# Moving the first attention group's operand preparation (V copies, Q/K split, constant fills) into the QKV tile loop

A Trainium2 kernel in raw Bass, reviewed for correctness before it was run.

## The reference

~~~python
import numpy as np
import jax
import jax.numpy as jnp
def _softmax(x, axis=-1):
    return jax.nn.softmax(x, axis=axis)
def _gelu(x):
    return jax.nn.gelu(x, approximate=True)
def _silu(x):
    return jax.nn.silu(x)
def _sigmoid(x):
    return jax.nn.sigmoid(x)
def _layernorm(x, axis=-1, eps=1e-05):
    m = jnp.mean(x, axis=axis, keepdims=True)
    v = jnp.var(x, axis=axis, keepdims=True)
    return (x - m) / jnp.sqrt(v + eps)
def _scatter_add(tgt, idx, src, axis=0):
    return tgt.at[idx].add(src)
def _segment_sum(src, seg, n):
    return jax.ops.segment_sum(src, seg, n)
kernel_name = 'mk_cond_seq_d2_seqx_r4_937145'
def setup_inputs(seed: int=0):
    np.random.seed(seed)
    _w = jnp.asarray
    def _rec_inputs():
        import jax
        import jax.numpy as jnp
        _rk = jax.random.key(seed)
        x = -0.0003482 + 1 * jax.random.normal(jax.random.fold_in(_rk, 1), (2, 1024, 288), jnp.float32)
        _lenS = 1024 - jax.random.randint(jax.random.fold_in(_rk, 7), (2,), 0, max(1, 1024 // 4) + 1, jnp.int32)
        _lenS2 = 1024 - jax.random.randint(jax.random.fold_in(_rk, 8), (2,), 0, max(1, 1024 // 4) + 1, jnp.int32)
        cond_1152 = 0.00257642 + 1.0011 * jax.random.normal(jax.random.fold_in(_rk, 11), (2, 288), jnp.float32)
        return (x, cond_1152)
    x, cond_1152 = _rec_inputs()
    def _L0_cond_setup():
        import jax, jax.numpy as jnp
        import numpy as np
        from jax.scipy.linalg import expm
        N, D, COND_DIM = (288, 64, 288)
        B, T = (16, 256)
        def _rotation(cond, W, b):
            v = jax.nn.silu(cond) @ W.T + b
            iu, ju = jnp.triu_indices(D, k=1)
            A = jnp.zeros((cond.shape[0], D, D), dtype=v.dtype)
            A = A.at[:, iu, ju].set(v).at[:, ju, iu].set(-v)
            return expm(A)
        key = jax.random.key(seed)
        k1, k2, k3, k4, k5 = jax.random.split(key, 5)
        x = jax.random.normal(k1, (B, T, N), dtype=jnp.float32)
        cond = jax.random.normal(k2, (B, COND_DIM), dtype=jnp.float32)
        P = jax.random.normal(k3, (N, D), dtype=jnp.float32)
        n_skew = D * (D - 1) // 2
        bound = 1.0 / np.sqrt(COND_DIM)
        W = jax.random.uniform(k4, (n_skew, COND_DIM), minval=-bound, maxval=bound, dtype=jnp.float32)
        b = jax.random.uniform(k5, (n_skew,), minval=-bound, maxval=bound, dtype=jnp.float32)
        return {'x': x, 'cond': cond, 'P': P, 'W': W, 'b': b}
    _L0_cond_all = _L0_cond_setup()
    _L0_cond_in = {k: v for k, v in _L0_cond_all.items() if k in ('P', 'W', 'b')}
    del _L0_cond_all
    def _L1_cond_setup():
        import jax, jax.numpy as jnp
        import numpy as np
        H = 288
        NH = 16
        HD = H // NH
        MLP = int(H * 4.0)
        EPS = 1e-06
        def _ln(z, scale=None):
            m = jnp.mean(z, axis=-1, keepdims=True)
            v = jnp.mean(jnp.square(z - m), axis=-1, keepdims=True)
            y = (z - m) * jax.lax.rsqrt(v + EPS)
            if scale is not None:
                y = y * scale
            return y
        key = jax.random.key(seed)
        ks = jax.random.split(key, 16)
        B, N = (16, 256)
        x = jax.random.normal(ks[0], (B, N, H), dtype=jnp.float32)
        c = jax.random.normal(ks[1], (B, H), dtype=jnp.float32)
        def xav(k, fan_in, fan_out):
            lim = np.sqrt(6.0 / (fan_in + fan_out))
            return jax.random.uniform(k, (fan_in, fan_out), jnp.float32, -lim, lim)
        w_mod = 0.02 * jax.random.normal(ks[2], (H, 6 * H), dtype=jnp.float32)
        b_mod = 0.02 * jax.random.normal(ks[3], (6 * H,), dtype=jnp.float32)
        w_qkv = xav(ks[4], H, 3 * H)
        b_qkv = jnp.zeros((3 * H,), jnp.float32)
        g_q = jnp.ones((HD,), jnp.float32)
        g_k = jnp.ones((HD,), jnp.float32)
        w_proj = xav(ks[5], H, H)
        b_proj = jnp.zeros((H,), jnp.float32)
        w1 = xav(ks[6], H, MLP)
        b1 = jnp.zeros((MLP,), jnp.float32)
        w2 = xav(ks[7], MLP, H)
        b2 = jnp.zeros((H,), jnp.float32)
        return dict(x=x, c=c, w_mod=w_mod, b_mod=b_mod, w_qkv=w_qkv, b_qkv=b_qkv, g_q=g_q, g_k=g_k, w_proj=w_proj, b_proj=b_proj, w1=w1, b1=b1, w2=w2, b2=b2)
    _L1_cond_all = _L1_cond_setup()
    _L1_cond_in = {k: v for k, v in _L1_cond_all.items() if k in ('w_mod', 'b_mod', 'w_qkv', 'b_qkv', 'g_q', 'g_k', 'w_proj', 'b_proj', 'w1', 'b1', 'w2', 'b2')}
    del _L1_cond_all
    return {'x': x, 'cond_1152': cond_1152, 'L0_cond_P': _L0_cond_in['P'], 'L0_cond_W': _L0_cond_in['W'], 'L0_cond_b': _L0_cond_in['b'], 'L1_cond_w_mod': _L1_cond_in['w_mod'], 'L1_cond_b_mod': _L1_cond_in['b_mod'], 'L1_cond_w_qkv': _L1_cond_in['w_qkv'], 'L1_cond_b_qkv': _L1_cond_in['b_qkv'], 'L1_cond_g_q': _L1_cond_in['g_q'], 'L1_cond_g_k': _L1_cond_in['g_k'], 'L1_cond_w_proj': _L1_cond_in['w_proj'], 'L1_cond_b_proj': _L1_cond_in['b_proj'], 'L1_cond_w1': _L1_cond_in['w1'], 'L1_cond_b1': _L1_cond_in['b1'], 'L1_cond_w2': _L1_cond_in['w2'], 'L1_cond_b2': _L1_cond_in['b2']}
def reference(x, cond_1152, L0_cond_P, L0_cond_W, L0_cond_b, L1_cond_w_mod, L1_cond_b_mod, L1_cond_w_qkv, L1_cond_b_qkv, L1_cond_g_q, L1_cond_g_k, L1_cond_w_proj, L1_cond_b_proj, L1_cond_w1, L1_cond_b1, L1_cond_w2, L1_cond_b2):
    import jax
    import jax.numpy as jnp
    def _L0_cond_ref(x, cond, P, W, b):
        import jax, jax.numpy as jnp
        import numpy as np
        from jax.scipy.linalg import expm
        N, D, COND_DIM = (288, 64, 288)
        B, T = (16, 256)
        def _rotation(cond, W, b):
            v = jax.nn.silu(cond) @ W.T + b
            iu, ju = jnp.triu_indices(D, k=1)
            A = jnp.zeros((cond.shape[0], D, D), dtype=v.dtype)
            A = A.at[:, iu, ju].set(v).at[:, ju, iu].set(-v)
            return expm(A)
        U, _ = jnp.linalg.qr(P)
        R = _rotation(cond, W, b)
        z = jnp.einsum('btn,nd->btd', x, U)
        z_rot = jnp.einsum('btd,bde->bte', z, R)
        x_rot = x + jnp.einsum('btd,nd->btn', z_rot - z, U)
        return x_rot
    def _L1_cond_ref(x, c, w_mod, b_mod, w_qkv, b_qkv, g_q, g_k, w_proj, b_proj, w1, b1, w2, b2):
        import jax, jax.numpy as jnp
        import numpy as np
        H = 288
        NH = 16
        HD = H // NH
        MLP = int(H * 4.0)
        EPS = 1e-06
        def _ln(z, scale=None):
            m = jnp.mean(z, axis=-1, keepdims=True)
            v = jnp.mean(jnp.square(z - m), axis=-1, keepdims=True)
            y = (z - m) * jax.lax.rsqrt(v + EPS)
            if scale is not None:
                y = y * scale
            return y
        B, N, _ = x.shape
        mod = jax.nn.swish(c) @ w_mod + b_mod
        sh_msa, sc_msa, g_msa, sh_mlp, sc_mlp, g_mlp = jnp.split(mod, 6, axis=1)
        xn = _ln(x) * (1 + sc_msa[:, None, :]) + sh_msa[:, None, :]
        qkv = xn @ w_qkv + b_qkv
        qkv = qkv.reshape(B, N, 3, NH, HD).transpose(2, 0, 3, 1, 4)
        q, k, v = (qkv[0], qkv[1], qkv[2])
        q = _ln(q, g_q)
        k = _ln(k, g_k)
        attn = jax.nn.softmax(jnp.einsum('bhqd,bhkd->bhqk', q, k) * HD ** (-0.5), axis=-1)
        o = jnp.einsum('bhqk,bhkd->bhqd', attn, v)
        o = o.transpose(0, 2, 1, 3).reshape(B, N, H) @ w_proj + b_proj
        x = x + g_msa[:, None, :] * o
        xn2 = _ln(x) * (1 + sc_mlp[:, None, :]) + sh_mlp[:, None, :]
        h = jax.nn.gelu(xn2 @ w1 + b1, approximate=True)
        x = x + g_mlp[:, None, :] * (h @ w2 + b2)
        return x
    x = _L0_cond_ref(x, cond_1152, L0_cond_P, L0_cond_W, L0_cond_b)
    x = _L1_cond_ref(x, cond_1152, L1_cond_w_mod, L1_cond_b_mod, L1_cond_w_qkv, L1_cond_b_qkv, L1_cond_g_q, L1_cond_g_k, L1_cond_w_proj, L1_cond_b_proj, L1_cond_w1, L1_cond_b1, L1_cond_w2, L1_cond_b2)
    return x
_drawn_inputs = setup_inputs
def setup_inputs(seed=0):
    import zlib
    import numpy as np
    out = dict(_drawn_inputs(seed))
    spreads = {'L1_cond_b_qkv': (0.0, 0.395),
     'L1_cond_g_q': (1.0, 0.6),
     'L1_cond_g_k': (1.0, 0.6),
     'L1_cond_b_proj': (0.0, 0.408),
     'L1_cond_b1': (0.0, 0.489),
     'L1_cond_b2': (0.0, 0.412)}
    factors = {'L1_cond_b_mod': 5.236}
    for name, (base, spread) in spreads.items():
        noise = np.random.default_rng([zlib.crc32(name.encode()), seed]).standard_normal(out[name].shape)
        drawn = base * np.exp(spread * noise) if base else spread * noise
        out[name] = jnp.asarray(drawn.astype(out[name].dtype))
    for name, factor in factors.items():
        out[name] = (out[name] * factor).astype(out[name].dtype)
    return out
~~~

## The kernel before

This version passed the check below.

Parts that the change does not touch are left out, as marked.

~~~python
from contextlib import ExitStack
import numpy as np
import concourse.bass as bass
from concourse import mybir
F32 = mybir.dt.float32
F16 = mybir.dt.float16
ALU = mybir.AluOpType
ACT = mybir.ActivationFunctionType
AX = mybir.AxisListType
B, T, H = 2, 1024, 288
D = 64
NH, HD = 16, 18
MLP = 4 * H
P128 = 128
TILES = T // P128
NT = B * TILES
KC = 96
NC = H // KC
HG = 4
GROUPS = B * NH // HG
GW = HG * HD
PARTS = 3
ROWS = 64
HP = HG // 2
PV_LAG = 2
EPS = 1e-6
SCORE_BOUND = 60.0
LAG = 8
SQUARINGS = 8
TAYLOR = 6
ROUNDS = SQUARINGS + TAYLOR
FF = MLP // P128
CH = 256
REM = H - 2 * P128
W_SCALE = 64.0
CHUNKS = B * T // CH
SH_MSA, SC_MSA, G_MSA, SH_MLP, SC_MLP, G_MLP = range(6)
T_AFTER = {9: 0, 12: 1}
O_AFTER = 3
# ... lines 40 to 52 left out
RING_PAIRS, RING_LEN = ring_units()
RING_AT = {p: (kind, n) for pair in RING_PAIRS for kind, n, p in pair}
def build(nc, x, x_t, cond_t, P, P_t, W_fold, b_fold, w_mod, b_mod_cols, b_mod, w_qkv, b_qkv, g_q, g_k,
          w_proj, b_proj, w1, b1_cols, w2, b2, b_mlp_cols, out):
    with ExitStack() as ctx:
        def sb(name, shape, dt=F32):
            return ctx.enter_context(nc.sbuf_tensor(name, shape, dt))
        def sem(name):
            return ctx.enter_context(nc.semaphore(name))
        ps = ctx.enter_context(nc.psum_tensor("ps", [P128, 8, 512], F32))
# ... lines 63 to 95 left out
        Y = arena1[0:D, 7200:7200 + B * H].rearrange("p (b f) -> p b f", b=B)
# ... lines 97 to 178 left out
        X = qk_mem[0:D, 256:768].rearrange("p (s m j) -> p s m j", s=2, m=4)
        FW = qk_mem[0:D, 768:896].rearrange("p (b j) -> p b j", b=B)
# ... lines 181 to 192 left out
        v_dram = nc.dram_tensor("v_scratch", [B, 4, 512], F32).ap()
# ... lines 194 to 244 left out
        def pairs_of(eng, body):
            half = TILES // 2
            for b in range(B):
                with eng.Fori(0, half - 1) as i:
                    body(half * b + i, TILES * b + 2 * i, b, b)
                body(half * (b + 1) - 1, TILES * (b + 1) - 2, b, b + 1 if b + 1 < B else None)
        def tiles_of(eng, step):
            def batches(t):
                return {d: (t + d) // TILES if 0 <= t + d < NT else None for d in range(-1, 3)}
# ... lines 254 to 274 left out
        ROW_TILES = B * NH * TILES
        @block.sync
        def _(sp):
# ... lines 278 to 307 left out
            where_shifted(sp, lambda: sp.wait_ge(row_done, ROW_TILES))
            sp.wait_ge(split_ready, 4 * (GROUPS // 2))
            sp.dma_start(w1_sb[:, 0:2, :], w1[0:2 * P128, :].rearrange("(c p) n -> p c n", p=P128)).then_inc(w1_loaded, 16)
            for g in range(PARTS):
                sp.dma_start(w1_sb[REM * g:REM * g + REM, 2, :], w1[2 * P128:H, :]).then_inc(w1_loaded, 16)
            sp.wait_ge(split_ready, 4 * GROUPS)
            sp.dma_start(w2_sb, w2.rearrange("(m p) n -> p m n", p=P128)).then_inc(w2_loaded, 16)
            out_t = out.rearrange("b (c j p) f -> (b c) p j f", p=P128, j=2)
            with sp.Fori(0, CHUNKS) as c:
                for j in range(2):
                    sp.wait_ge(y_ready[j], c + 1)
                    sp.dma_start(out_t[bass.ds(c, 1), :, j, :].rearrange("c p f -> p (c f)"), y_out[:, j, :]).then_inc(y_stored[j], 16)
            for j in range(2):
                sp.wait_ge(y_stored[j], 16 * CHUNKS)
        @block.gpsimd
        def _(pool):
# ... lines 324 to 345 left out
            for c in range(8):
                if c == 5:
                    diagonal_rsqrt()
                part = elim_mask[:, 8 * c:8 * c + 8, :]
                step(pool.memset(part, -1.0))
                step(select(part, ALU.is_equal, 0.0, -8 * c, [[-1, 8], [0, D]], 1))
                select(part, ALU.is_gt, 0.0, -8 * c, [[-1, 8], [1, D]], 0).then_inc(mask_ready, 1)
                if c == 0:
                    pool.memset(silu[:, :, :], 0.0).then_inc(silu_step, 1)
# ... lines 355 to 386 left out
            pool.wait_ge(foldb_ready, 1)
            for part, mask in ((v_up, fold_up), (v_low, fold_low)):
                pool.tensor_tensor(part, fold_b, mask[:, :].unsqueeze(1).broadcast_to([32, B, D]), ALU.mult).then_inc(vparts_ready, 1)
            pool.wait_ge(row_loaded, 16 * 6)
            pool.tensor_tensor(g_row[:, :], gq_row, gk_row, ALU.mult).then_inc(rows_ready, 1)
            pool.wait_ge(rows_ready, 1)
            pool.tensor_scalar(g_row[:, :], g_row[:, :], float(HD), None, ALU.mult).then_inc(rows_ready, 1)
            for _ in range(4):
                diagonal_rsqrt()
            pool.wait_ge(gate_ready, 4)
            for r in range(2):
                for b in range(B):
                    pool.tensor_tensor(gate_bias[:, r, b, :], gate[:, r, b, :], bo_row[:, r, :], ALU.mult).then_inc(rows_ready, 1)
            def layer_rstd(n, j):
                pool.wait_ge(mv_ready, n + 1)
                pool.tensor_tensor(var_eps[:, 0:1], mean_var[:, 0, 1:2], eps_layer[:, :], ALU.add).then_inc(vareps_ready, 1)
                pool.wait_ge(vareps_ready, n + 1)
                pool.tensor_tensor(rstd[:, 0:1], var_eps[:, 0:1], neg_half[:, 0:1], ALU.pow).then_inc(rstd_ready, 1)
                pool.tensor_copy(x_sb[:, bass.ds(n, 1), :].rearrange("p t f -> p (t f)"), x_cur[:, j, :]).then_inc(xkept, 1)
            pool.wait_ge(flag_ready, 2)
            layer_rstd(0, 0)
            def step_a(n, j, batch):
                if batch[1] is not None:
                    layer_rstd(n + 1, 1 - j)
                pool.wait_ge(qkc_ready, 2 * n + 2)
                wait(pool, qkn_ready, 2 * n)
                pool.tensor_tensor(k_g, qk_c[:, j, 1, :], g_row[:, :], ALU.mult).then_inc(kg_ready, 1)
            tiles_of(pool, step_a)
            pool.memset(v_op[:, :, :, :, HD:HD + 1], 1.0).then_inc(vop_set, 1)
            pool.memset(v_op[:, :, :, :, HD + 1:32], 0.0).then_inc(vop_set, 1)
            pool.memset(qk_split[:, :, :, :, PARTS * HD:ROWS], 0.0).then_inc(vop_set, 1)
            def copy_v(g, par):
                wait(pool, pv_done, 16 * g - 16)
                pool.tensor_copy(v_op[:, par, :, :, 0:HD].rearrange("p t h d -> p (t h) d"),
                                 v_all[:, bass.ds(g, 1), :, :, :].rearrange("p g t h d -> p (g t h) d")).then_inc(vop_ready, 1)
            pool.wait_ge(qkn_ready, 2 * NT)
            pool.wait_ge(qkv_used, NT)
            copy_v(0, 0)
            copy_v(1, 1)
            with pool.Fori(0, GROUPS // 2 - 1) as i:
                copy_v(2 * i + 2, 0)
                copy_v(2 * i + 3, 1)
            def c_inputs(n, j, b):
                t = n - TILES * b
                wait(pool, oT2_psum, n - 1)
                pool.tensor_copy(o_row[:, j, :].rearrange("p (g f) -> p g f", g=4),
                                 o_tok[:, 4 * b:4 * b + 4, bass.ds(t, 1), :].rearrange("p g t f -> p g (t f)")).then_inc(orow_ready, 1)
                wait(pool, x2_ready, n - 1)
                pool.tensor_tensor(x_gb[:, j, :], x_sb[:, bass.ds(n, 1), :].rearrange("p t f -> p (t f)"),
                                   gate_bias[:, 0, b, :], ALU.add).then_inc(xgb_ready, 1)
            def c_rstd(n, j):
                pool.wait_ge(mv2_ready, n + 1)
                pool.tensor_tensor(var_eps[:, j:j + 1], mean_var[:, j, 1:2], eps_layer[:, :], ALU.add).then_inc(vareps2_ready, 1)
                pool.wait_ge(vareps2_ready, n + 1)
                pool.tensor_tensor(rstd[:, j:j + 1], var_eps[:, j:j + 1], neg_half[:, 0:1], ALU.pow).then_inc(rstd2_ready, 1)
            def c_out_residual(c_no, n, j, b):
                wait(pool, y_ready[j], c_no)
                pool.tensor_tensor(x_gb2[:, j, :], x_cur[:, j, :],
                                   gate_bias[:, 1, b, :], ALU.add).then_inc(xgb2_ready[j], 1)
            pool.wait_ge(o_ready, GROUPS)
# ... lines 447 to 462 left out
        def _(act):
# ... lines 464 to 475 left out
            act.wait_ge(const_ready, 1)
            low = ps[0:D, 4, 0:B * 32].rearrange("p (b r) -> p b r", b=B)
            act.activation(lowT[:, :, 32:D], low, ACT.Copy).then_inc(lowT_ready, 1)
            act.activation(neg_lowT, low, ACT.Copy, scale=-1.0).then_inc(lowT_ready, 1)
            act.wait_ge(skew_psum, 1)
            sk = ps[0:D, 3, 0:B * D].rearrange("p (b j) -> p b j", b=B)
# ... lines 482 to 504 left out
            def fill_z(n, j):
                wait(act, rot_ready, n - 1)
                act.activation(z_slot[:, j, :], z0_all[:, bass.ds(n, 1), :].rearrange("p t k -> p (t k)"),
                               ACT.Copy).then_inc(zslot_ready, 1)
            def modulate(n, j, b):
# ... lines 510 to 515 left out
            def head_deviation(n):
                act.wait_ge(ssq_ready, n + 1)
                wait(act, hrstd_ready, n)
                act.activation(head_sd, head_ssq, ACT.Sqrt, bias=eps_head[:, :]).then_inc(hsd_ready, 1)
            act.wait_ge(z0_ready, NT // 2)
            for n in range(2):
                fill_z(n, n)
            act.wait_ge(modcol_ready, 3)
            modulate(0, 0, 0)
            def step_a(n, j, batch):
                if batch[-1] is not None:
                    head_deviation(n - 1)
# ... lines 528 to 533 left out
                act.activation(qk_sq, qk_c[:, j, :, :], ACT.Square).then_inc(sq_ready, 1)
            tiles_of(act, step_a)
            head_deviation(NT - 1)
            def exp_unit(g, u):
                act.wait_ge(s_ready, 32 * g + u + 1)
                wait(act, pv_done, 16 * g + u // 2 - 3)
                act.activation(prob[:, u % 8, :], ps[:, 2 * slot_of(u):2 * slot_of(u) + 2, :].rearrange("p a q -> p (a q)"),
                               ACT.Exp, scale=HD ** -0.5).then_inc(exp_done, 1)
# ... lines 542 to 584 left out
        def _(pe):
            Z, M, N = ps[:, 0, :], ps[:, 1, :], ps[:, 2, :]
# ... lines 587 to 711 left out
            E = X[:, (ROUNDS - 1) % 2, :, :]
# ... lines 713 to 742 left out
            rotate(1, 1, 0)
            def step_a(n, j, batch):
                pe.wait_ge(xT_ready, n + 1)
                wait(pe, qkv_used, n - 1)
                qkv(n, j, 0)
                qkv(n, j, 1)
# ... lines 749 to 752 left out
                qkv(n, j, 2)
            tiles_of(pe, step_a)
            def bank(slot, a):
                return ps[:, 2 * slot + a, :]
            def slot_free(g, p, before, after):
                back = (p - 3) % RING_LEN
                while back not in RING_AT or back < p and (
                        RING_AT[back][0] == "O" and not before or RING_AT[back][0] == "T" and not after):
                    back = (back - 3) % RING_LEN
                kind, n = RING_AT[back]
# ... lines 763 to 765 left out
                elif kind == "T":
                    wait(pe, op_ready, HP * of + HP + n + 1)
                else:
                    wait(pe, o_ready, of)
            def turn_qk(g_next, h, slot):
                pe.wait_ge(split_ready, 4 * g_next + 4)
                for a in range(2):
                    to = bank(slot, a).bitcast(F16)
                    for t in range(TILES):
                        mm = pe.transpose(to[:, P128 * t:P128 * t + P128],
                                          qk_split[:, t, a, 2 * h:2 * h + 2, :].rearrange("p e r -> p (e r)"), ident16[:, :])
                mm.then_inc(t_psum, 1)
            def scores(g, u, par, slot):
                kt, a, h = u // 4, u // 2 % 2, u % 2
                if u < 2:
                    pe.wait_ge(op_ready, HP * g + h + 1)
                for e in range(2):
                    rows = slice(ROWS * e, ROWS * e + ROWS)
                    mm = pe.matmul(bank(slot, e), qk_op[rows, par, 1, h, P128 * kt:P128 * kt + P128],
                                   qk_op[rows, par, 0, h, 512 * a:512 * a + 512], start=True, stop=True,
                                   tile_position=(ROWS * e, 0))
                mm.then_inc(s_ready, 1)
            def weigh_v(g, w, par):
                kt, a = w // 2, w % 2
                pe.wait_ge(exp_done, 32 * g + 2 * w + 2)
                if w < 2:
                    pe.wait_ge(vop_ready, g + 1)
                    wait(pe, oacc_ready, 2 * g + a - 1)
                for h in range(HG):
                    mm = pe.matmul(ps[32 * h:32 * h + 32, 6 + a, :], v_op[:, par, kt, h, :],
                                   prob[:, (2 * w + h // 2) % 8, 512 * (h % 2):512 * (h % 2) + 512], start=(kt == 0), stop=(kt == TILES - 1),
                                   tile_position=(0, 32 * h))
                mm.then_inc(pv_done, 1)
            def turn_o(g, slot):
                pe.wait_ge(oacc_ready, 2 * g + 2)
                for t in range(TILES):
                    mm = pe.transpose(bank(slot, t // 4)[:, P128 * (t % 4):P128 * (t % 4) + P128], o_acc[:, P128 * t:P128 * t + P128],
                                      ident[:, :])
                mm.then_inc(oT_psum, 1)
            def group_b(g, par, before, after):
                for v in range(16):
                    for kind, n, p in RING_PAIRS[v]:
                        if kind == "S":
                            slot_free(g, p, before, after)
                            scores(g, n, par, p % 3)
                        elif kind == "T" and after:
                            slot_free(g, p, before, after)
                            turn_qk(g + 1, n, p % 3)
                        elif kind == "O" and before:
                            slot_free(g, p, before, after)
                            turn_o(g - 1, p % 3)
                        if kind == "S" and n % 2 == 1:
                            if v >= PV_LAG:
                                weigh_v(g, v - PV_LAG, par)
                            elif before:
                                weigh_v(g - 1, 16 - PV_LAG + v, 1 - par)
            pe.wait_ge(vop_set, 3)
            for h in range(HP):
                turn_qk(0, h, h)
            group_b(0, 0, False, True)
            with pe.Fori(0, GROUPS // 2 - 1) as i:
                group_b(2 * i + 1, 1, True, True)
                group_b(2 * i + 2, 0, True, True)
            group_b(GROUPS - 1, 1, True, False)
            for w in range(16 - PV_LAG, 16):
                weigh_v(GROUPS - 1, w, 1)
            pe.wait_ge(exp_done, 32 * GROUPS)
            turn_o(GROUPS - 1, 0)
            pe.wait_ge(o_ready, GROUPS)
            def row_head_pe(g, h, m):
                pe.wait_ge(row_in, 3 * m + 3)
                for a in range(2):
                    for t in range(TILES):
                        mm = pe.transpose(ps[0:HD, 2 * a + t // 4, P128 * (t % 4):P128 * (t % 4) + P128], row_qk[:, a, t, :], ident[:, :])
                mm.then_inc(row_turned, 1)
            def row_tile_pe(g, h, t, n):
                pe.wait_ge(row_q_ready, n + 1)
                for a in range(2):
                    mm = pe.matmul(ps[:, 4 + a, :], row_q, row_ops[:, 1, 512 * a:512 * a + 512], start=True, stop=True)
# ... lines 845 to 866 left out
            def c_turn_x(n):
                pe.wait_ge(xn2_ready, n + 1)
                wait(pe, xT2_ready, n)
                for c in range(2):
                    pe.transpose(ps[:, 2, P128 * c:P128 * c + P128], xn[:, P128 * c:P128 * c + P128], ident[:, :])
                for g in range(PARTS):
                    mm = pe.matmul(ps[REM * g:REM * g + REM, 2, 2 * P128:3 * P128], xn[:, 2 * P128:H], ident[:, :],
                                   start=True, stop=True, tile_position=(0, REM * g))
                mm.then_inc(xT2_psum, 1)
            def c_up(c_no, n0, m):
# ... lines 877 to 880 left out
                for c in range(2):
                    for i, (w, xs) in enumerate(((w1_h, xn2_h), (w1_h, xn2_l), (w1_l, xn2_h))):
                        pe.matmul(to, w[:, c, cols], xs[:, c, :], start=(c == i == 0), stop=False)
                pe.matmul(to, w1_h[0:PARTS * REM, 2, cols], xn2_h[0:PARTS * REM, 2, :], start=False, stop=True).then_inc(h_psum, 1)
            def c_down(c_no, j, ms):
                if ms.start == 0:
                    wait(pe, gated2_ready[j], c_no)
                tokens = slice(P128 * j, P128 * j + P128)
                for m in ms:
                    if j == 0:
                        pe.wait_ge(hl_ready, FF * c_no + m + 1)
                    for i, (h, w) in enumerate(((hid_h, w2_h), (hid_h, w2_l), (hid_l, w2_h))):
                        mm = pe.matmul(ps[:, 6 + j, 0:H], h[:, m, tokens], w[:, m, :],
                                       start=(m == i == 0), stop=(m == FF - 1 and i == 2))
                if ms.stop == FF:
                    mm.then_inc(y_psum, 1)
# ... lines 897 to 925 left out
        def _(dve):
            Z, M, N = ps[:, 0, :], ps[:, 1, :], ps[:, 2, :]
# ... lines 928 to 938 left out
            def z_step(k):
                dve.wait_ge(z_ready, k + 1)
                if k % LAG == LAG - 1:
                    read_diagonal()
                if k % LAG == 0 and k > 0:
                    scale_r(k // LAG - 1)
                if k == D - 1:
# ... lines 946 to 977 left out
            def modulation_columns():
                dve.wait_ge(modT_psum, 2)
                for r, blocks in ((0, 4), (1, 2)):
                    src = ps[0:KC, 7 - r, 0:NC * P128].rearrange("p (c g q) -> p g c q", c=NC, g=4)[:, 0:blocks, :, 0:B]
                    for b in range(B):
                        ins = dve.tensor_tensor(mod_col[:, 4 * r:4 * r + blocks, :, b], src[:, :, :, b],
                                                bm_col[:, 4 * r:4 * r + blocks, :], ALU.add)
                    ins.then_inc(modcol_ready, 1)
# ... lines 986 to 988 left out
            def mlp_columns():
                dve.wait_ge(mlpT_psum, 2)
                for s, (bank, row) in enumerate(((7, 96), (6, 0))):
                    for rows, cs in ((P128, slice(0, 2)), (PARTS * REM, slice(2, 3))):
                        src = ps[0:rows, bank, 0:3 * P128].rearrange("p (c q) -> p c q", c=3)[:, cs, row:row + B]
                        ins = dve.tensor_tensor(mod_mlp[0:rows, s, cs, :], src,
                                                bm_mlp[0:rows, s, cs].unsqueeze(2).broadcast_to([rows, cs.stop - cs.start, B]), ALU.add)
                        ins.then_inc(modmlp_ready, 1)
                dve.wait_ge(modmlp_ready, 4)
                for rows, cs in ((P128, slice(0, 2)), (PARTS * REM, slice(2, 3))):
                    dve.tensor_scalar(mod_mlp[0:rows, 1, cs, :], mod_mlp[0:rows, 1, cs, :], 1.0, None, ALU.add).then_inc(modmlp_ready, 1)
            def gate_rows(r, b):
# ... lines 1001 to 1005 left out
                if it < D:
                    z_step(it)
                if it == D:
                    scale_r(D // LAG - 1)
                if it >= LAG:
                    m_step(it - LAG)
                if it in (17, 19, 21, 23):
                    weight_sum((it - 17) // 2)
                if it == 50:
                    modulation_columns()
                if it == 56:
                    mlp_columns()
                if it in (52, 56, 60, 64):
                    gate_rows((it - 52) // 8, (it - 52) // 4 % 2)
            dve.wait_ge(sign_step, D)
            dve.tensor_tensor_reduce(out=junk[:, :], in0=signs[:, :], in1=ident[0:D, 0:D], scale=-2.0, scalar=0.0,
                                     op0=ALU.mult, op1=ALU.add, accum_out=sign_of[:, :]).then_inc(sign_ready, 1)
            dve.wait_ge(sign_ready, 1)
            dve.tensor_scalar(Winv[:, :], Z[0:D, D:2 * D], diag_rs[:, 0:1], sign_of[:, 0:1], ALU.mult, ALU.mult).then_inc(winv_ready, 1)
            def tile_of(n):
                return x_sb[:, bass.ds(n, 1), :].rearrange("p t f -> p (t f)")
            def rotated(n, j):
                dve.wait_ge(rot_ready, n + 1)
                wait(dve, xkept, n - 1)
                dve.tensor_tensor(x_cur[:, j, :], ps[:, 0, 0:H], tile_of(n), ALU.add).then_inc(xrot_ready, 1)
                dve.wait_ge(xrot_ready, n + 1)
                dve.bn_stats(stats[:, :], x_cur[:, j, :]).then_inc(stats_ready, 1)
            def mean_and_variance():
                dve.bn_aggr(mean_var[:, 0, :], stats[:, :]).then_inc(mv_ready, 1)
            def normalise(n, j):
                dve.wait_ge(rstd_ready, n + 1)
                wait(dve, xT_psum, n)
                dve.tensor_scalar(xn[:, :], x_cur[:, j, :], mean_var[:, 0, 0:1], rstd[:, 0:1], ALU.subtract, ALU.mult).then_inc(xn_ready, 1)
            def bias_qk(n, j, a):
                dve.wait_ge(qkv_psum, 3 * n + a + 1)
                if a == 0:
                    wait(dve, qkn_ready, 2 * n - 2)
                dve.tensor_tensor(qk_c[:, j, a, :], ps[:, 2 + 3 * j + a, 0:H], bias_row[:, H * a:H * a + H], ALU.add).then_inc(qkc_ready, 1)
            def bias_v(n, t, j, b):
                dve.wait_ge(qkv_psum, 3 * n + 3)
                dve.tensor_tensor(v_all[:, 4 * b:4 * b + 4, bass.ds(t, 1), :, :].rearrange("p g t h d -> p g (t h d)"),
                                  ps[:, 4 + 3 * j, 0:H].rearrange("p (g f) -> p g f", g=4),
                                  bias_row[:, 2 * H:3 * H].rearrange("p (g f) -> p g f", g=4), ALU.add).then_inc(qkv_used, 1)
            def square_sums(n):
                dve.wait_ge(sq_ready, n + 1)
                dve.tensor_reduce(head_ssq, qk_sq.rearrange("p a (h d) -> p (a h) d", d=HD), AX.X, ALU.add).then_inc(ssq_ready, 1)
            def head_norms(n, t, j, b):
                dve.wait_ge(hsd_ready, n + 1)
                wait(dve, qkn_ready, 2 * n)
                dve.reciprocal(head_rstd, head_sd).then_inc(hrstd_ready, 1)
                dve.wait_ge(hrstd_ready, n + 1)
                dve.wait_ge(kg_ready, n + 1)
                for a, src in ((0, qk_c[:, j, 0, :]), (1, k_g)):
                    dve.tensor_tensor(qkn[:, 4 * b:4 * b + 4, bass.ds(t, 1), a, :, :].rearrange("p g t h d -> p g (t h) d"),
                                      src.rearrange("p (g h d) -> p g h d", g=4, h=HG),
                                      head_rstd[:, 16 * a:16 * a + 16].rearrange("p (g h) -> p g h", g=4).unsqueeze(3)
                                      .broadcast_to([P128, 4, HG, HD]), ALU.mult).then_inc(qkn_ready, 1)
            dve.wait_ge(rows_ready, 2)
            dve.tensor_tensor(xn[:, :], g_row[:, :], g_row[:, :], ALU.mult).then_inc(g_step, 1)
# ... lines 1065 to 1073 left out
            dve.wait_ge(stats_ready, 1)
            mean_and_variance()
            normalise(0, 0)
            dve.wait_ge(wcen_ready, NC + 1)
            def step_a(n, j, batch):
                before, after = batch[-1], batch[1]
                if after is not None:
                    rotated(n + 1, 1 - j)
                    dve.wait_ge(stats_ready, n + 2)
                if before is not None:
                    bias_v(n - 1, n - 1 - TILES * before, 1 - j, before)
                if after is not None:
                    mean_and_variance()
                if before is not None:
                    square_sums(n - 1)
                bias_qk(n, j, 0)
                if after is not None:
                    normalise(n + 1, 1 - j)
                if before is not None:
                    head_norms(n - 1, n - 1 - TILES * before, 1 - j, before)
                bias_qk(n, j, 1)
            tiles_of(dve, step_a)
            bias_v(NT - 1, TILES - 1, 1, B - 1)
            square_sums(NT - 1)
            head_norms(NT - 1, TILES - 1, 1, B - 1)
            def split_qk(g):
                src = qkn[:, bass.ds(g, 1), :, :, :, :].rearrange("p g t a h d -> p (g t) a h d")
                part = [qk_split[:, :, :, :, HD * r:HD * r + HD] for r in range(PARTS)]
                wait(dve, t_psum, HP * g)
                for a in range(2):
                    dve.tensor_copy(part[0][:, :, a], src[:, :, a]).then_inc(split_h, 1)
                for a, low, high in ((0, 2, 1), (1, 1, 2)):
                    dve.wait_ge(split_h, 2 * g + 1 + a)
                    dve.tensor_tensor(part[low][:, :, a], src[:, :, a], part[0][:, :, a], ALU.subtract).then_inc(split_ready, 1)
                    dve.tensor_copy(part[high][:, :, a], part[0][:, :, a]).then_inc(split_ready, 1)
            def read_operands(g, par, h, slot):
                dve.wait_ge(t_psum, HP * g + h + 1)
                dve.tensor_scalar(qk_op[:, par, 0, h, :], ps[:, 2 * slot, :].bitcast(F16), q_factor[:, :], None, ALU.mult)
                ins = dve.tensor_copy(qk_op[:, par, 1, h, :], ps[:, 2 * slot + 1, :].bitcast(F16))
                ins.then_inc(op_ready, 1)
            def read_output(g):
                for a in range(2):
                    dve.wait_ge(pv_done, 16 * g + 15 + a)
                    if a == 0:
                        wait(dve, oT_psum, g)
                    dve.tensor_copy(o_acc[:, 512 * a:512 * a + 512], ps[:, 6 + a, :]).then_inc(oacc_ready, 1)
            def divide_output(g, slot):
                dve.wait_ge(oT_psum, g + 1)
                src = ps[:, 2 * slot:2 * slot + 2, :].rearrange("p a (t h d) -> p (a t) h d", h=HG, d=32)
                dve.reciprocal(den_inv[:, :, :].unsqueeze(3), src[:, :, :, HD:HD + 1]).then_inc(den_ready, 1)
                dve.wait_ge(den_ready, g + 1)
                dve.tensor_tensor(o_tok[:, bass.ds(g, 1), :, :].rearrange("p g t (h d) -> p (g t) h d", d=HD), src[:, :, :, 0:HD],
                                  den_inv[:, :, :].unsqueeze(3).broadcast_to([P128, TILES, HG, HD]), ALU.mult).then_inc(o_ready, 1)
            units = [(kind, n, p % 3) for pair in RING_PAIRS for kind, n, p in pair if kind != "S"]
            def group_b(g, par, before, after):
                if before:
                    read_output(g - 1)
                for kind, n, slot in units:
                    if kind == "T" and after:
                        if n == 0:
                            split_qk(g + 1)
                        read_operands(g + 1, 1 - par, n, slot)
                    if kind == "O" and before:
                        divide_output(g - 1, slot)
            def split_weights():
                low = slice(REM, 2 * REM)
                dve.wait_ge(w1_loaded, 16 * (1 + PARTS))
                dve.tensor_scalar(w1_h[0:PARTS * REM, 2, :], w1_sb[0:PARTS * REM, 2, :], W_SCALE, None, ALU.mult).then_inc(w_half, 1)
                dve.tensor_scalar(w1_h[:, 0:2, :], w1_sb[:, 0:2, :], W_SCALE, None, ALU.mult).then_inc(w_half, 1)
                dve.wait_ge(w_half, 2)
                dve.scalar_tensor_tensor(out=w1_h[low, 2, :], in0=w1_sb[low, 2, :], scalar=W_SCALE, in1=w1_h[low, 2, :],
                                         op0=ALU.mult, op1=ALU.subtract).then_inc(w_split, 1)
                for c in range(2):
                    dve.scalar_tensor_tensor(out=w1_l[:, c, :], in0=w1_sb[:, c, :], scalar=W_SCALE, in1=w1_h[:, c, :],
                                             op0=ALU.mult, op1=ALU.subtract).then_inc(w_split, 1)
                dve.wait_ge(w2_loaded, 16)
                dve.tensor_scalar(w2_h, w2_sb, W_SCALE, None, ALU.mult).then_inc(w_half, 1)
                dve.wait_ge(w_half, 3)
                for ms in (slice(0, 3), slice(3, 6), slice(6, 9)):
                    dve.scalar_tensor_tensor(out=w2_l[:, ms, :], in0=w2_sb[:, ms, :], scalar=W_SCALE, in1=w2_h[:, ms, :],
                                             op0=ALU.mult, op1=ALU.subtract).then_inc(w_split, 1)
            dve.wait_ge(qkn_ready, 2 * NT)
            split_qk(0)
            for h in range(HP):
                read_operands(0, 0, h, h)
            group_b(0, 0, False, True)
            with dve.Fori(0, GROUPS // 2 - 1) as i:
                group_b(2 * i + 1, 1, True, True)
                group_b(2 * i + 2, 0, True, True)
            group_b(GROUPS - 1, 1, True, False)
            dve.wait_ge(vop_ready, GROUPS)
            where(dve, False, split_weights)
            read_output(GROUPS - 1)
            divide_output(GROUPS - 1, 0)
            def row_head_dve(g, h, m):
                for a in range(2):
                    dve.tensor_copy(row_qk[:, a, :, :].unsqueeze(2),
                                    qkn[:, bass.ds(g, 1), :, a, bass.ds(h, 1), :].rearrange("p g t h d -> p (g t) h d")).then_inc(row_in, 1)
                dve.tensor_copy(row_v.unsqueeze(2), v_all[:, bass.ds(g, 1), :, bass.ds(h, 1), :].rearrange("p g t h d -> p (g t) h d")).then_inc(row_in, 1)
                dve.wait_ge(row_turned, m + 1)
                dve.tensor_copy(row_ops, ps[0:HD, 0:4, :].rearrange("p (a s) t -> p a (s t)", a=2)).then_inc(row_ops_ready, 1)
            def row_tile_dve(g, h, t, n):
                dve.wait_ge(row_ops_ready, HG * g + h + 1)
                dve.tensor_copy(row_q, row_ops[:, 0, :].rearrange("p (t q) -> p t q", q=P128)[:, bass.ds(t, 1), :].rearrange("p t q -> p (t q)")).then_inc(row_q_ready, 1)
                dve.wait_ge(row_s, n + 1)
                dve.tensor_reduce(row_max, ps[:, 4:6, :].rearrange("p a q -> p (a q)"), AX.X, ALU.max).then_inc(row_max_ready, 1)
# ... lines 1180 to 1186 left out
                dve.wait_ge(row_o, n + 1)
                dve.tensor_scalar(o_tok[:, bass.ds(g, 1), bass.ds(t, 1), :].rearrange("p g t (h d) -> p (g t h) d", d=HD)[:, bass.ds(h, 1), :]
                                  .rearrange("p h d -> p (h d)"), ps[:, 0, 0:HD], row_rcp, None, ALU.mult).then_inc(row_done, 1)
            def row_attention():
# ... lines 1191 to 1208 left out
            def c_normalise(n, j, stats_of):
                dve.wait_ge(rstd2_ready, n + 1)
                wait(dve, xT2_psum, n)
                if stats_of is not None:
                    dve.wait_ge(stats2_ready, stats_of + 1)
                dve.tensor_scalar(xn[:, :], x_cur[:, j, :], mean_var[:, j, 0:1], rstd[:, j:j + 1], ALU.subtract, ALU.mult).then_inc(xn2_ready, 1)
            def split_x(n, j):
                dve.wait_ge(xT2_ready, n + 1)
                cols, low = slice(P128 * j, P128 * j + P128), slice(2 * REM, 3 * REM)
                dve.tensor_copy(xn2_h[0:PARTS * REM, 2, cols], xn2T[0:PARTS * REM, 2, cols]).then_inc(xh_ready, 1)
                dve.tensor_copy(xn2_h[:, 0:2, cols], xn2T[:, 0:2, cols]).then_inc(xh_ready, 1)
                dve.wait_ge(xh_ready, 2 * n + 2)
                dve.tensor_tensor(xn2_h[low, 2, cols], xn2T[low, 2, cols], xn2_h[low, 2, cols], ALU.subtract)
                dve.tensor_tensor(xn2_l[:, :, cols], xn2T[:, 0:2, cols], xn2_h[:, 0:2, cols], ALU.subtract).then_inc(xsplit_ready, 1)
            def split_hid(c_no, m):
                dve.wait_ge(h_ready, FF * c_no + m + 1)
                dve.tensor_copy(hid_h[:, m, :], hid[:, m, :]).then_inc(hh_ready, 1)
                dve.wait_ge(hh_ready, FF * c_no + m + 1)
                dve.tensor_tensor(hid_l[:, m, :], hid[:, m, :], hid_h[:, m, :], ALU.subtract).then_inc(hl_ready, 1)
            def c_first(n0, b, uses):
                c_gate(n0, b, None)
# ... lines 1230 to 1249 left out
            def chunk_c(c_no, n0, b, b_next):
                for m in range(FF):
                    split_hid(c_no, m)
                    if b_next is not None and m == 2:
                        c_first(n0 + 2, b_next, c_no + 1)
                if b_next is not None:
# ... lines 1256 to 1272 left out
def rows_of_128(vectors):
    full = vectors[:, :2 * P128].reshape(-1, 2, P128)
    rest = np.tile(vectors[:, 2 * P128:], (1, 4))[:, None, :]
    return np.concatenate([full, rest], axis=1).transpose(2, 0, 1)
def kernel(**inputs):
# ... lines 1278 to 1281 left out
    W = np.concatenate([a["L0_cond_W"], np.zeros((1, H), a["L0_cond_W"].dtype)])
# ... lines 1283 to 1308 left out
    args = [nc.dram_tensor(k, v.shape, mybir.dt.from_np(v.dtype), kind="ExternalInput").ap() for k, v in arrays.items()]
    out = nc.dram_tensor("out", (B, T, H), F32, kind="ExternalOutput").ap()
# ... lines 1311 to 1314 left out
~~~

## The change

The change shortens the gap between the per-tile QKV phase and the attention phase. Batch 0 is complete after eight tiles, so the GpSimd copies of V for groups 0 and 1 and the VectorE fp16 split of Q/K for group 0 are issued at tile `TILES + 1`, while batch 1 is still being processed. The constant fills of `v_op` and `qk_split` move ahead of the tile loop. TensorE gains a wait on `qkv_used`, because `split_ready` no longer implies that the phase's PSUM banks have been read.

~~~diff
--- before.py
+++ after.py
@@ -407,23 +407,24 @@
             layer_rstd(0, 0)
             def step_a(n, j, batch):
                 if batch[1] is not None:
                     layer_rstd(n + 1, 1 - j)
+                if isinstance(n, int) and n == TILES + 1:
+                    pool.wait_ge(qkv_used, TILES)
+                    for g in range(2):
+                        copy_v(g, g)
                 pool.wait_ge(qkc_ready, 2 * n + 2)
                 wait(pool, qkn_ready, 2 * n)
                 pool.tensor_tensor(k_g, qk_c[:, j, 1, :], g_row[:, :], ALU.mult).then_inc(kg_ready, 1)
-            tiles_of(pool, step_a)
+            def copy_v(g, par):
+                wait(pool, pv_done, 16 * g - 16)
+                pool.tensor_copy(v_op[:, par, :, :, 0:HD].rearrange("p t h d -> p (t h) d"),
+                                 v_all[:, bass.ds(g, 1), :, :, :].rearrange("p g t h d -> p (g t h d)")).then_inc(vop_ready, 1)
             pool.memset(v_op[:, :, :, :, HD:HD + 1], 1.0).then_inc(vop_set, 1)
             pool.memset(v_op[:, :, :, :, HD + 1:32], 0.0).then_inc(vop_set, 1)
             pool.memset(qk_split[:, :, :, :, PARTS * HD:ROWS], 0.0).then_inc(vop_set, 1)
-            def copy_v(g, par):
-                wait(pool, pv_done, 16 * g - 16)
-                pool.tensor_copy(v_op[:, par, :, :, 0:HD].rearrange("p t h d -> p (t h) d"),
-                                 v_all[:, bass.ds(g, 1), :, :, :].rearrange("p g t h d -> p (g t h) d")).then_inc(vop_ready, 1)
-            pool.wait_ge(qkn_ready, 2 * NT)
+            tiles_of(pool, step_a)
             pool.wait_ge(qkv_used, NT)
-            copy_v(0, 0)
-            copy_v(1, 1)
             with pool.Fori(0, GROUPS // 2 - 1) as i:
                 copy_v(2 * i + 2, 0)
                 copy_v(2 * i + 3, 1)
             def c_inputs(n, j, b):
@@ -819,8 +820,9 @@
                                 weigh_v(g, v - PV_LAG, par)
                             elif before:
                                 weigh_v(g - 1, 16 - PV_LAG + v, 1 - par)
             pe.wait_ge(vop_set, 3)
+            pe.wait_ge(qkv_used, NT - 1)
             for h in range(HP):
                 turn_qk(0, h, h)
             group_b(0, 0, False, True)
             with pe.Fori(0, GROUPS // 2 - 1) as i:
@@ -1023,8 +1025,18 @@
             dve.wait_ge(sign_ready, 1)
             dve.tensor_scalar(Winv[:, :], Z[0:D, D:2 * D], diag_rs[:, 0:1], sign_of[:, 0:1], ALU.mult, ALU.mult).then_inc(winv_ready, 1)
             def tile_of(n):
                 return x_sb[:, bass.ds(n, 1), :].rearrange("p t f -> p (t f)")
+            def split_qk(g):
+                src = qkn[:, bass.ds(g, 1), :, :, :, :].rearrange("p g t a h d -> p (g t) a h d")
+                part = [qk_split[:, :, :, :, HD * r:HD * r + HD] for r in range(PARTS)]
+                wait(dve, t_psum, HP * g)
+                for a in range(2):
+                    dve.tensor_copy(part[0][:, :, a], src[:, :, a]).then_inc(split_h, 1)
+                for a, low, high in ((0, 2, 1), (1, 1, 2)):
+                    dve.wait_ge(split_h, 2 * g + 1 + a)
+                    dve.tensor_tensor(part[low][:, :, a], src[:, :, a], part[0][:, :, a], ALU.subtract).then_inc(split_ready, 1)
+                    dve.tensor_copy(part[high][:, :, a], part[0][:, :, a]).then_inc(split_ready, 1)
             def rotated(n, j):
                 dve.wait_ge(rot_ready, n + 1)
                 wait(dve, xkept, n - 1)
                 dve.tensor_tensor(x_cur[:, j, :], ps[:, 0, 0:H], tile_of(n), ALU.add).then_inc(xrot_ready, 1)
@@ -1091,22 +1103,15 @@
                     normalise(n + 1, 1 - j)
                 if before is not None:
                     head_norms(n - 1, n - 1 - TILES * before, 1 - j, before)
                 bias_qk(n, j, 1)
+                if isinstance(n, int) and n == TILES + 1:
+                    dve.wait_ge(qkn_ready, 2 * TILES)
+                    split_qk(0)
             tiles_of(dve, step_a)
             bias_v(NT - 1, TILES - 1, 1, B - 1)
             square_sums(NT - 1)
             head_norms(NT - 1, TILES - 1, 1, B - 1)
-            def split_qk(g):
-                src = qkn[:, bass.ds(g, 1), :, :, :, :].rearrange("p g t a h d -> p (g t) a h d")
-                part = [qk_split[:, :, :, :, HD * r:HD * r + HD] for r in range(PARTS)]
-                wait(dve, t_psum, HP * g)
-                for a in range(2):
-                    dve.tensor_copy(part[0][:, :, a], src[:, :, a]).then_inc(split_h, 1)
-                for a, low, high in ((0, 2, 1), (1, 1, 2)):
-                    dve.wait_ge(split_h, 2 * g + 1 + a)
-                    dve.tensor_tensor(part[low][:, :, a], src[:, :, a], part[0][:, :, a], ALU.subtract).then_inc(split_ready, 1)
-                    dve.tensor_copy(part[high][:, :, a], part[0][:, :, a]).then_inc(split_ready, 1)
             def read_operands(g, par, h, slot):
                 dve.wait_ge(t_psum, HP * g + h + 1)
                 dve.tensor_scalar(qk_op[:, par, 0, h, :], ps[:, 2 * slot, :].bitcast(F16), q_factor[:, :], None, ALU.mult)
                 ins = dve.tensor_copy(qk_op[:, par, 1, h, :], ps[:, 2 * slot + 1, :].bitcast(F16))
@@ -1152,9 +1157,8 @@
                 for ms in (slice(0, 3), slice(3, 6), slice(6, 9)):
                     dve.scalar_tensor_tensor(out=w2_l[:, ms, :], in0=w2_sb[:, ms, :], scalar=W_SCALE, in1=w2_h[:, ms, :],
                                              op0=ALU.mult, op1=ALU.subtract).then_inc(w_split, 1)
             dve.wait_ge(qkn_ready, 2 * NT)
-            split_qk(0)
             for h in range(HP):
                 read_operands(0, 0, h, h)
             group_b(0, 0, False, True)
             with dve.Fori(0, GROUPS // 2 - 1) as i:
~~~

## The check

The check is the build for the chip, then a run in the instruction-level simulator with its race detector on. The run must end, and the outputs must be finite and agree with the reference within bounds. The ways it can end:

A. it passes
B. a data race: two accesses to the same memory (SBUF, PSUM or DRAM) that nothing orders, a PSUM bank conflict among them
C. a semaphore race: a wait that different increments can meet, or an increment or clear that is not ordered with a wait and can change what the wait sees
D. deadlock or hang: instructions wait on each other for ever, whether the build finds the cycle, the simulator stops, or the run times out
E. NaN or inf turns up in an output or on the way
F. wrong values: finite, but they differ from the reference by more than the check allows
G. a read of memory that was never written or still holds another tile's data, or an access out of bounds
H. the build refuses the kernel: no space, an operand or instruction that the hardware rules do not allow, or a check of the builder such as low-precision accumulation
I. the chip stops the program with an error

## The review, before the run

**PSUM banks at the phase boundary (highest visible risk).** `split_ready >= 4` used to follow `dve.wait_ge(qkn_ready, 2 * NT)`, so it covered every PSUM read of the tile phase. Now it is met around tile 9. `turn_qk(0, h, h)` for h = 0, 1 writes banks 0 to 3.
- Bank 0: its last reader is `rotated(15)`, issued in DVE step 14.
- Bank 1: not visible, but it appears to be the transposed-x bank that ScalarE's `modulate` reads. If so, `pe.wait_ge(xT_ready, n + 1)` before `qkv(15)` closes it.
- Banks 2 and 3: even tiles use `2 + 3 * j + a`, so tile 14 is the last user. `bias_qk(14, 0)` and `bias_qk(14, 1)` precede `bias_v(14)`, which is the 15th `qkv_used` increment.
- The new `pe.wait_ge(qkv_used, NT - 1)` waits for 15, which is the exact count.
- Tile 15 sits in banks 5, 6 and 7, and DVE may still be reading them while PE transposes. No bank is shared.
- Slot 2 (banks 4, 5) and the output banks 6, 7 are first written by `scores` and `weigh_v`. The first scores wait on `op_ready`. `read_operands` increments it only after the retained `dve.wait_ge(qkn_ready, 2 * NT)`. Safe.

**V copies.** Groups 0 to 3 belong to batch 0.
- `pool.wait_ge(qkv_used, TILES)` waits for 8, meaning `bias_v(0..7)`, so the groups 0 and 1 of `v_all` being read are complete.
- Concurrent DVE writes go to groups 4 to 7, which are disjoint.
- The waits inside `copy_v` are -16 and 0 for g = 0, 1, the same calls as before.
- `vop_ready` still totals 2 + 2·3 = 8 = GROUPS. Later copies keep `qkv_used >= NT` and `pv_done >= 16` for g = 2.
- Dropping the pool's `qkn_ready` wait loses no data dependency of `copy_v`.

**Q/K split.**
- At n = 9, `head_norms(8)` has already been issued, so `qkn_ready >= 16` covers tiles 0 to 7 without a stall.
- `split_h` and `split_ready` counts are unchanged: 2 and 4 per group.
- `split_qk(1)` still waits for `t_psum >= 2` before overwriting `qk_split`.
- The SP thresholds 16 and 32, which gate the w1 and w2 loads, still need groups 3 and 7.

**Deadlock.**
- Pool at tile 9 first runs `layer_rstd(10)`, which needs `mv_ready` 11 from DVE step 9. That step needs `xkept >= 9`, already given.
- `qkv_used` 8 comes from DVE step 8. No cycle.
- Everything rests on tile 9 reaching `step_a` as a Python int. `tiles_of` is not fully visible. Its batch map differs between tiles 8 and 9 (`batch[-1]` is 0 and then 1). If tiles go in even/odd pairs, as the two-slot `j` suggests, pair (8, 9) must be peeled. A grouping that loops from tile 9 would skip both blocks, and PE would hang on `split_ready`.

**Constant fills.** The three memsets touch columns disjoint from the copies and the split, and `pe.wait_ge(vop_set, 3)` remains before PE reads them. They now run right after `layer_rstd(0, 0)`, that is after `mv_ready >= 1`, so the elimination and matrix-exponential work feeding tile 0 is behind them.

**Least trust: storage sharing.** The allocations of `v_op` and `qk_split` are not visible, and the kernel does overlay memory (`arena1`, `qk_mem`).
- In the old order the memsets followed `qkc_ready >= 32` but not `head_norms(15)` or `qkv(15, 2)`. That already excludes overlap with `qk_c`, `k_g` and probably the QKV weights.
- It does not exclude `z0_all` or the rotation operand, which die earlier. An overlap there would now be a race or wrong values.
- Nothing shown indicates such an overlap.

**Python scope, shapes, numerics.** `copy_v` is defined before `tiles_of` runs, and `split_qk` before `step_a`. Operands, dtypes and arithmetic are identical, so numerics do not move.

Chances: A 70%, B 10%, C 1%, D 8%, E 1%, F 5%, G 2%, H 2%, I 1%.
Forecast: A.

## The result

The version passed the check.

## An earlier try

An earlier version of this change failed with a data race:

~~~text
PsumBankConflict: PSUM bank conflict (core 0): PE WRITE(ps) and the earlier DVE READ(ps) both use PSUM bank 3, partitions 0-31, and nothing orders them: the earlier instruction is DVE instruction #727 and engine PE is only synchronized with DVE instructions through #723. Two engines may not access one 2048-byte PSUM bank within the same 32-partition quadrant at the same time, reads included and whether or not their bytes overlap (here partitions 0-127 on DVE and 0-127 on PE): the bank is one single-ported RAM per partition and the hardware does not arbitrate. On trn2 the NEFF runs to completion and NRT reports TRAINIUM_NC_ERROR_TYPE_PSUM_COLLISION (NRT_EXEC_COMPLETED_WITH_ERR, code 1004), a colliding read can return corrupted data and a colliding Activation or DVE write is mostly dropped; measured for every pairing of a PE write, an Activation read or write and a DVE read or write in one block, clean across quadrants and across banks. Order the two with a semaphore wait, or put them on different banks. (neuron-cc's scheduler fences such pairs, in a pass concourse does not run; Tile serializes the accesses to each PSUM bank.)
[cut]
~~~

From that version to this one:

~~~diff
--- before.py
+++ after.py
@@ -417,18 +417,19 @@
                 pool.tensor_tensor(k_g, qk_c[:, j, 1, :], g_row[:, :], ALU.mult).then_inc(kg_ready, 1)
             def copy_v(g, par):
                 wait(pool, pv_done, 16 * g - 16)
                 pool.tensor_copy(v_op[:, par, :, :, 0:HD].rearrange("p t h d -> p (t h) d"),
                                  v_all[:, bass.ds(g, 1), :, :, :].rearrange("p g t h d -> p (g t h d)")).then_inc(vop_ready, 1)
             pool.memset(v_op[:, :, :, :, HD:HD + 1], 1.0).then_inc(vop_set, 1)
             pool.memset(v_op[:, :, :, :, HD + 1:32], 0.0).then_inc(vop_set, 1)
             pool.memset(qk_split[:, :, :, :, PARTS * HD:ROWS], 0.0).then_inc(vop_set, 1)
             tiles_of(pool, step_a)
+            pool.wait_ge(qkv_used, NT)
             with pool.Fori(0, GROUPS // 2 - 1) as i:
                 copy_v(2 * i + 2, 0)
                 copy_v(2 * i + 3, 1)
             def c_inputs(n, j, b):
                 t = n - TILES * b
                 wait(pool, oT2_psum, n - 1)
                 pool.tensor_copy(o_row[:, j, :].rearrange("p (g f) -> p g f", g=4),
                                  o_tok[:, 4 * b:4 * b + 4, bass.ds(t, 1), :].rearrange("p g t f -> p g (t f)")).then_inc(orow_ready, 1)
                 wait(pool, x2_ready, n - 1)
@@ -814,18 +815,19 @@
                         elif kind == "O" and before:
                             slot_free(g, p, before, after)
                             turn_o(g - 1, p % 3)
                         if kind == "S" and n % 2 == 1:
                             if v >= PV_LAG:
                                 weigh_v(g, v - PV_LAG, par)
                             elif before:
                                 weigh_v(g - 1, 16 - PV_LAG + v, 1 - par)
             pe.wait_ge(vop_set, 3)
+            pe.wait_ge(qkv_used, NT - 1)
             for h in range(HP):
                 turn_qk(0, h, h)
             group_b(0, 0, False, True)
             with pe.Fori(0, GROUPS // 2 - 1) as i:
                 group_b(2 * i + 1, 1, True, True)
                 group_b(2 * i + 2, 0, True, True)
             group_b(GROUPS - 1, 1, True, False)
             for w in range(16 - PV_LAG, 16):
                 weigh_v(GROUPS - 1, w, 1)
@@ -1149,18 +1151,19 @@
                 for c in range(2):
                     dve.scalar_tensor_tensor(out=w1_l[:, c, :], in0=w1_sb[:, c, :], scalar=W_SCALE, in1=w1_h[:, c, :],
                                              op0=ALU.mult, op1=ALU.subtract).then_inc(w_split, 1)
                 dve.wait_ge(w2_loaded, 16)
                 dve.tensor_scalar(w2_h, w2_sb, W_SCALE, None, ALU.mult).then_inc(w_half, 1)
                 dve.wait_ge(w_half, 3)
                 for ms in (slice(0, 3), slice(3, 6), slice(6, 9)):
                     dve.scalar_tensor_tensor(out=w2_l[:, ms, :], in0=w2_sb[:, ms, :], scalar=W_SCALE, in1=w2_h[:, ms, :],
                                              op0=ALU.mult, op1=ALU.subtract).then_inc(w_split, 1)
+            dve.wait_ge(qkn_ready, 2 * NT)
             for h in range(HP):
                 read_operands(0, 0, h, h)
             group_b(0, 0, False, True)
             with dve.Fori(0, GROUPS // 2 - 1) as i:
                 group_b(2 * i + 1, 1, True, True)
                 group_b(2 * i + 2, 0, True, True)
             group_b(GROUPS - 1, 1, True, False)
             dve.wait_ge(vop_ready, GROUPS)
             where(dve, False, split_weights)
~~~

## Which parts matter

Each of these was run through the same check:

- the change without its part at lines 418 to 823 (from `def copy_v(g, par):`) of the kernel before: deadlocked ("DeadlockException: Deadlock detected! / simulate(): machine quiescent with 12 timeline(s) still parked — deadlock: /   core 0 I-2378: parked on SemWait { wait: SyncWait { sync_type: semaphore, id: 178, ant_name: Some("xn_ready"), wait_mode: sem_ge_imm, wait_value: Some(2), wait_reg: None }, receive_overhead_ns: 12 }")
- the change without its part at lines 1099 to 1156 (from `def split_qk(g):`) of the kernel before: failed with a data race ("RaceCondition: Single-core race (core 0) / WRITE(arena2) without proper synchronization with prior op READ(arena2) which is PE instruction #575, but this WRITE is only synchronized with PE instructions through #574. / Prior Instruction I-2794 :  PE Matmult wait:S[split_ready]>=4 out=[dt.float16@ps_set:[[8192, 128], [1, 128]]] in=[dt.float16@ident16_set:[[128, 128], [1, 128]], dt.float16@arena2_set+8192:[[22656, 128], [1, 128]]] start_tensor_calc=True stop_tensor_calc=True is_transpose=True tile_size=(128, 128) tile_position=(0, 0) ")

## Why

**PSUM bank 3 at the phase boundary.** `turn_qk(0, 1, 1)` has PE transpose into `bank(1, 0)` and `bank(1, 1)`, which are banks 2 and 3. VectorE reads bank 3 in `bias_qk` through `ps[:, 2 + 3 * j + a, 0:H]` for `a = 1` on even tiles, so tile 14 is the last.

Before the change, PE's wait on `split_ready` covered this, because `split_qk(0)` stood after `dve.wait_ge(qkn_ready, 2 * NT)`. With the split moved to tile 9, `split_ready` no longer says that VectorE has finished tile 14. The added line `pe.wait_ge(qkv_used, NT - 1)` restores the order. It waits for 15, which is `bias_v(14)`. That call opens VectorE's step 15, after `bias_qk(14, 0, 1)` has closed step 14.

The earlier try lacked this line and failed on bank 3, a PE write against a VectorE read. PE was synchronised through #723 and the read was #727. If waits take no number, the gap fits the end of step 14: `normalise(15)`, then one reciprocal and two multiplies of `head_norms(13)`, then `bias_qk(14, 0, 1)`. The report does not name the instruction. A threshold of `NT - 2` would name `bias_v(13)`, which comes before that read, so it would not help (not run).

**One split, not two.** `split_qk(0)` guards itself with `wait(dve, t_psum, HP * g)`, whose value is 0 for group 0. With that value it holds nothing back, so the kernel relies on its running once, before PE's transposes. The run that left out lines 1099 to 1156 kept the old call as well. Nothing ordered the second call's write of `qk_split` after the read by a PE transpose that waits on `split_ready>=4`, and a race on `arena2` was reported. A PE read ahead of that second write also shows that the early split had executed, so on VectorE tile 9 does reach `step_a` as a Python int.

**The GpSimd tile loop.** The run that left out lines 418 to 823 lost `tiles_of(pool, step_a)` altogether: its old call was removed and its new one not added. In code order GpSimd ran `layer_rstd(0, 0)`, then the fills, then the old `pool.wait_ge(qkn_ready, 2 * NT)`. VectorE's `normalise(1, ...)` stands before all of the `qkn_ready` increments and waits for `rstd_ready` 2, which only the missing loop gives. So `xn_ready` stayed at 1, and the tool printed a wait for 2. This run says nothing about the PE wait or the timing of the copies.

**V copies.** `pool.wait_ge(qkv_used, TILES)` waits for 8, which means `bias_v(0)` to `bias_v(7)`, all of batch 0. Groups 0 and 1 lie there, and later `bias_v` calls write groups 4 to 7. `vop_ready` reaches 2 + 2·3 = 8, as `dve.wait_ge(vop_ready, GROUPS)` needs. Had tile 9 been inside a runtime loop on GpSimd, neither early copy would be issued: `copy_v(2, 0)` would wait for `pv_done` 16, while `weigh_v(0, ...)` on PE waits for `vop_ready` 1, so both would hang with the count at 0. The pass excludes this.

**Early fills.** The three memsets touch columns that neither the copies nor the split write, and `pe.wait_ge(vop_set, 3)` still precedes PE's reads. The pass reports no clash with storage that was in use earlier.

**Not settled.** The earlier try also lacked `pool.wait_ge(qkv_used, NT)` and `dve.wait_ge(qkn_ready, 2 * NT)`. Neither was left out alone, so whether each is needed is not run. The reader of bank 1 stands in omitted lines; the pass shows only that nothing is unordered there.

## On a chip

The pass does not show that the gap between the phases became shorter: no timing is shown. By the Trainium skill's page "SBUF — State Buffer", a VectorE instruction with two SBUF inputs, or one in a two-port mode, can block a GpSimd instruction that reads SBUF, and the copies of V now run beside VectorE's tile work. How much that costs on a chip rests on nothing shown.

## The review in hindsight

The forecast of A was right. The deciding step was to ask what `split_ready` had covered before the move and no longer did. The review then went through the banks that `turn_qk` overwrites for their last readers, with bank 1's reader left as not visible, and placed `bias_qk(14, 1)` ahead of the fifteenth `qkv_used` increment: "which is the exact count". The earlier try failed on bank 3, one of the two banks it counted there.

Its doubt about the peeling of tile 9 was reasonable, since `tiles_of` is among the lines left out. The pass closes it, and the run with two splits closes it for VectorE. Its place of least trust, shared storage, was also fair: the race text shows that `qk_split` lies in `arena2`, and the pass shows no clash there. No real flaw stands out.

## What to carry to other kernels

When a producer is moved earlier, list everything that its semaphore used to imply for the consumer, not only the data it carries. Here `split_ready` had also stood for "the old PSUM banks are read", and the earlier try raced as soon as that was lost. Find the last access of each bank by every other engine, and check that the wait names, directly or through an engine that has itself waited for it, an increment carried by that access or by a later datapath instruction or drain of the same engine (an increment on a trailing nop does not by itself signal completion), counted exactly. A moved call must leave its old place too: a second call without a reuse guard raced with the reader of the first.
